# Moving one layer-1 item to the split high/low path, making a second layer-2 item in parts, and reordering the slot schedule

A Trainium2 kernel in raw Bass, reviewed for correctness before it was run.

## The reference

~~~python
import numpy as np
import jax
import jax.numpy as jnp
def _softmax(x, axis=-1):
    return jax.nn.softmax(x, axis=axis)
def _gelu(x):
    return jax.nn.gelu(x, approximate=True)
def _silu(x):
    return jax.nn.silu(x)
def _sigmoid(x):
    return jax.nn.sigmoid(x)
def _layernorm(x, axis=-1, eps=1e-05):
    m = jnp.mean(x, axis=axis, keepdims=True)
    v = jnp.var(x, axis=axis, keepdims=True)
    return (x - m) / jnp.sqrt(v + eps)
def _scatter_add(tgt, idx, src, axis=0):
    return tgt.at[idx].add(src)
def _segment_sum(src, seg, n):
    return jax.ops.segment_sum(src, seg, n)
kernel_name = 'mk_dlrm_tower_d1_rec_r8_01dc1e'
def setup_inputs(seed: int=0):
    np.random.seed(seed)
    _w = jnp.asarray
    def _rec_inputs():
        import jax
        import jax.numpy as jnp
        _tk = jax.random.key(seed)
        dense_ctx = jax.random.normal(jax.random.fold_in(_tk, 190), (1024, 16), jnp.float32)
        ids = jnp.stack([jax.random.randint(jax.random.fold_in(_tk, 200 + f), (1024,), 0, v, jnp.int32) for f, v in enumerate([125000, 1250, 1000, 125000, 125000, 1250, 12500, 1250, 1000, 1000, 1250, 125000, 1250, 12500, 1250, 1250, 1000, 1000, 12500, 125000, 125000, 1250, 125000, 125000, 12500, 125000, 125000, 125000, 12500, 125000, 12500, 1000])], axis=1)
        tbl_0 = 0.05 * jax.random.normal(jax.random.fold_in(_tk, 500 + 0), (125000, 16), jnp.float32)
        tbl_1 = 0.05 * jax.random.normal(jax.random.fold_in(_tk, 500 + 1), (1250, 16), jnp.float32)
        tbl_2 = 0.05 * jax.random.normal(jax.random.fold_in(_tk, 500 + 2), (1000, 16), jnp.float32)
        tbl_3 = 0.05 * jax.random.normal(jax.random.fold_in(_tk, 500 + 3), (125000, 16), jnp.float32)
        tbl_4 = 0.05 * jax.random.normal(jax.random.fold_in(_tk, 500 + 4), (125000, 16), jnp.float32)
        tbl_5 = 0.05 * jax.random.normal(jax.random.fold_in(_tk, 500 + 5), (1250, 16), jnp.float32)
        tbl_6 = 0.05 * jax.random.normal(jax.random.fold_in(_tk, 500 + 6), (12500, 16), jnp.float32)
        tbl_7 = 0.05 * jax.random.normal(jax.random.fold_in(_tk, 500 + 7), (1250, 16), jnp.float32)
        tbl_8 = 0.05 * jax.random.normal(jax.random.fold_in(_tk, 500 + 8), (1000, 16), jnp.float32)
        tbl_9 = 0.05 * jax.random.normal(jax.random.fold_in(_tk, 500 + 9), (1000, 16), jnp.float32)
        tbl_10 = 0.05 * jax.random.normal(jax.random.fold_in(_tk, 500 + 10), (1250, 16), jnp.float32)
        tbl_11 = 0.05 * jax.random.normal(jax.random.fold_in(_tk, 500 + 11), (125000, 16), jnp.float32)
        tbl_12 = 0.05 * jax.random.normal(jax.random.fold_in(_tk, 500 + 12), (1250, 16), jnp.float32)
        tbl_13 = 0.05 * jax.random.normal(jax.random.fold_in(_tk, 500 + 13), (12500, 16), jnp.float32)
        tbl_14 = 0.05 * jax.random.normal(jax.random.fold_in(_tk, 500 + 14), (1250, 16), jnp.float32)
        tbl_15 = 0.05 * jax.random.normal(jax.random.fold_in(_tk, 500 + 15), (1250, 16), jnp.float32)
        tbl_16 = 0.05 * jax.random.normal(jax.random.fold_in(_tk, 500 + 16), (1000, 16), jnp.float32)
        tbl_17 = 0.05 * jax.random.normal(jax.random.fold_in(_tk, 500 + 17), (1000, 16), jnp.float32)
        tbl_18 = 0.05 * jax.random.normal(jax.random.fold_in(_tk, 500 + 18), (12500, 16), jnp.float32)
        tbl_19 = 0.05 * jax.random.normal(jax.random.fold_in(_tk, 500 + 19), (125000, 16), jnp.float32)
        tbl_20 = 0.05 * jax.random.normal(jax.random.fold_in(_tk, 500 + 20), (125000, 16), jnp.float32)
        tbl_21 = 0.05 * jax.random.normal(jax.random.fold_in(_tk, 500 + 21), (1250, 16), jnp.float32)
        tbl_22 = 0.05 * jax.random.normal(jax.random.fold_in(_tk, 500 + 22), (125000, 16), jnp.float32)
        tbl_23 = 0.05 * jax.random.normal(jax.random.fold_in(_tk, 500 + 23), (125000, 16), jnp.float32)
        tbl_24 = 0.05 * jax.random.normal(jax.random.fold_in(_tk, 500 + 24), (12500, 16), jnp.float32)
        tbl_25 = 0.05 * jax.random.normal(jax.random.fold_in(_tk, 500 + 25), (125000, 16), jnp.float32)
        tbl_26 = 0.05 * jax.random.normal(jax.random.fold_in(_tk, 500 + 26), (125000, 16), jnp.float32)
        tbl_27 = 0.05 * jax.random.normal(jax.random.fold_in(_tk, 500 + 27), (125000, 16), jnp.float32)
        tbl_28 = 0.05 * jax.random.normal(jax.random.fold_in(_tk, 500 + 28), (12500, 16), jnp.float32)
        tbl_29 = 0.05 * jax.random.normal(jax.random.fold_in(_tk, 500 + 29), (125000, 16), jnp.float32)
        tbl_30 = 0.05 * jax.random.normal(jax.random.fold_in(_tk, 500 + 30), (12500, 16), jnp.float32)
        tbl_31 = 0.05 * jax.random.normal(jax.random.fold_in(_tk, 500 + 31), (1000, 16), jnp.float32)
        _rk = jax.random.fold_in(_tk, 7)
        W_top1 = 0.0606339 * jax.random.normal(jax.random.fold_in(_tk, 801), (272, 512), jnp.float32)
        W_top2 = 0.0441942 * jax.random.normal(jax.random.fold_in(_tk, 802), (512, 256), jnp.float32)
        W_top3 = 0.0625 * jax.random.normal(jax.random.fold_in(_tk, 803), (256, 1), jnp.float32)
        b_top1 = jnp.zeros((512,), jnp.float32)
        b_top2 = jnp.zeros((256,), jnp.float32)
        return (dense_ctx, ids, tbl_0, tbl_1, tbl_2, tbl_3, tbl_4, tbl_5, tbl_6, tbl_7, tbl_8, tbl_9, tbl_10, tbl_11, tbl_12, tbl_13, tbl_14, tbl_15, tbl_16, tbl_17, tbl_18, tbl_19, tbl_20, tbl_21, tbl_22, tbl_23, tbl_24, tbl_25, tbl_26, tbl_27, tbl_28, tbl_29, tbl_30, tbl_31, W_top1, b_top1, W_top2, b_top2, W_top3)
    dense_ctx, ids, tbl_0, tbl_1, tbl_2, tbl_3, tbl_4, tbl_5, tbl_6, tbl_7, tbl_8, tbl_9, tbl_10, tbl_11, tbl_12, tbl_13, tbl_14, tbl_15, tbl_16, tbl_17, tbl_18, tbl_19, tbl_20, tbl_21, tbl_22, tbl_23, tbl_24, tbl_25, tbl_26, tbl_27, tbl_28, tbl_29, tbl_30, tbl_31, W_top1, b_top1, W_top2, b_top2, W_top3 = _rec_inputs()
    def _L0_rec_setup():
        import jax, jax.numpy as jnp
        import numpy as np
        NUM_FIELDS = 32
        EMBED_DIM = 16
        BATCH = 512
        CROSS_SIZES = [128, 128, 128]
        def _cin_forward(x, Ws, bs):
            x0 = x
            h = x
            xs = []
            n_layers = len(Ws)
            for i in range(n_layers):
                B, F, E = x0.shape
                G = h.shape[1]
                z = (x0[:, :, None, :] * h[:, None, :, :]).reshape(B, F * G, E)
                y = jax.nn.relu(jnp.einsum('oc,bce->boe', Ws[i], z) + bs[i][None, :, None])
                if i != n_layers - 1:
                    half = y.shape[1] // 2
                    x_keep, h = (y[:, :half, :], y[:, half:, :])
                else:
                    x_keep, h = (y, y)
                xs.append(x_keep)
            return jnp.sum(jnp.concatenate(xs, axis=1), axis=2)
        key = jax.random.key(seed)
        ks = jax.random.split(key, 8)
        x = jax.random.normal(ks[0], (BATCH, NUM_FIELDS, EMBED_DIM), dtype=jnp.float32)
        prev = NUM_FIELDS
        inp = {'x': x}
        for i, cs in enumerate(CROSS_SIZES):
            in_ch = NUM_FIELDS * prev
            scale = 1.0 / np.sqrt(in_ch)
            inp[f'W{i}'] = jax.random.uniform(ks[1 + 2 * i], (cs, in_ch), dtype=jnp.float32, minval=-scale, maxval=scale)
            inp[f'b{i}'] = jax.random.uniform(ks[2 + 2 * i], (cs,), dtype=jnp.float32, minval=-scale, maxval=scale)
            prev = cs // 2
        return inp
    _L0_rec_all = _L0_rec_setup()
    _L0_rec_in = {k: v for k, v in _L0_rec_all.items() if k in ('W0', 'b0', 'W1', 'b1', 'W2', 'b2')}
    del _L0_rec_all
    return {'dense_ctx': dense_ctx, 'ids': ids, 'tbl_0': tbl_0, 'tbl_1': tbl_1, 'tbl_2': tbl_2, 'tbl_3': tbl_3, 'tbl_4': tbl_4, 'tbl_5': tbl_5, 'tbl_6': tbl_6, 'tbl_7': tbl_7, 'tbl_8': tbl_8, 'tbl_9': tbl_9, 'tbl_10': tbl_10, 'tbl_11': tbl_11, 'tbl_12': tbl_12, 'tbl_13': tbl_13, 'tbl_14': tbl_14, 'tbl_15': tbl_15, 'tbl_16': tbl_16, 'tbl_17': tbl_17, 'tbl_18': tbl_18, 'tbl_19': tbl_19, 'tbl_20': tbl_20, 'tbl_21': tbl_21, 'tbl_22': tbl_22, 'tbl_23': tbl_23, 'tbl_24': tbl_24, 'tbl_25': tbl_25, 'tbl_26': tbl_26, 'tbl_27': tbl_27, 'tbl_28': tbl_28, 'tbl_29': tbl_29, 'tbl_30': tbl_30, 'tbl_31': tbl_31, 'W_top1': W_top1, 'b_top1': b_top1, 'W_top2': W_top2, 'b_top2': b_top2, 'W_top3': W_top3, 'L0_rec_W0': _L0_rec_in['W0'], 'L0_rec_b0': _L0_rec_in['b0'], 'L0_rec_W1': _L0_rec_in['W1'], 'L0_rec_b1': _L0_rec_in['b1'], 'L0_rec_W2': _L0_rec_in['W2'], 'L0_rec_b2': _L0_rec_in['b2']}
def reference(dense_ctx, ids, tbl_0, tbl_1, tbl_2, tbl_3, tbl_4, tbl_5, tbl_6, tbl_7, tbl_8, tbl_9, tbl_10, tbl_11, tbl_12, tbl_13, tbl_14, tbl_15, tbl_16, tbl_17, tbl_18, tbl_19, tbl_20, tbl_21, tbl_22, tbl_23, tbl_24, tbl_25, tbl_26, tbl_27, tbl_28, tbl_29, tbl_30, tbl_31, W_top1, b_top1, W_top2, b_top2, W_top3, L0_rec_W0, L0_rec_b0, L0_rec_W1, L0_rec_b1, L0_rec_W2, L0_rec_b2):
    import jax
    import jax.numpy as jnp
    def _L0_rec_ref(x, W0, b0, W1, b1, W2, b2):
        import jax, jax.numpy as jnp
        import numpy as np
        NUM_FIELDS = 32
        EMBED_DIM = 16
        BATCH = 512
        CROSS_SIZES = [128, 128, 128]
        def _cin_forward(x, Ws, bs):
            x0 = x
            h = x
            xs = []
            n_layers = len(Ws)
            for i in range(n_layers):
                B, F, E = x0.shape
                G = h.shape[1]
                z = (x0[:, :, None, :] * h[:, None, :, :]).reshape(B, F * G, E)
                y = jax.nn.relu(jnp.einsum('oc,bce->boe', Ws[i], z) + bs[i][None, :, None])
                if i != n_layers - 1:
                    half = y.shape[1] // 2
                    x_keep, h = (y[:, :half, :], y[:, half:, :])
                else:
                    x_keep, h = (y, y)
                xs.append(x_keep)
            return jnp.sum(jnp.concatenate(xs, axis=1), axis=2)
        return _cin_forward(x, [W0, W1, W2], [b0, b1, b2])
    e = jnp.stack([tbl_0[ids[:, 0]], tbl_1[ids[:, 1]], tbl_2[ids[:, 2]], tbl_3[ids[:, 3]], tbl_4[ids[:, 4]], tbl_5[ids[:, 5]], tbl_6[ids[:, 6]], tbl_7[ids[:, 7]], tbl_8[ids[:, 8]], tbl_9[ids[:, 9]], tbl_10[ids[:, 10]], tbl_11[ids[:, 11]], tbl_12[ids[:, 12]], tbl_13[ids[:, 13]], tbl_14[ids[:, 14]], tbl_15[ids[:, 15]], tbl_16[ids[:, 16]], tbl_17[ids[:, 17]], tbl_18[ids[:, 18]], tbl_19[ids[:, 19]], tbl_20[ids[:, 20]], tbl_21[ids[:, 21]], tbl_22[ids[:, 22]], tbl_23[ids[:, 23]], tbl_24[ids[:, 24]], tbl_25[ids[:, 25]], tbl_26[ids[:, 26]], tbl_27[ids[:, 27]], tbl_28[ids[:, 28]], tbl_29[ids[:, 29]], tbl_30[ids[:, 30]], tbl_31[ids[:, 31]]], axis=1)
    z = _L0_rec_ref(e, L0_rec_W0, L0_rec_b0, L0_rec_W1, L0_rec_b1, L0_rec_W2, L0_rec_b2)
    z = z.reshape(z.shape[0], -1)
    h = jnp.concatenate([z, dense_ctx], axis=1)
    h = jnp.maximum(h @ W_top1 + b_top1, 0.0)
    h = jnp.maximum(h @ W_top2 + b_top2, 0.0)
    y = h @ W_top3
    return y
_drawn_inputs = setup_inputs
def setup_inputs(seed=0):
    import zlib
    import numpy as np
    out = dict(_drawn_inputs(seed))
    spreads = {'b_top1': (0.0, 0.356), 'b_top2': (0.0, 0.402)}
    factors = {'tbl_0': 8.0,
     'tbl_1': 8.0,
     'tbl_2': 8.0,
     'tbl_3': 8.0,
     'tbl_4': 8.0,
     'tbl_5': 8.0,
     'tbl_6': 8.0,
     'tbl_7': 8.0,
     'tbl_8': 8.0,
     'tbl_9': 8.0,
     'tbl_10': 8.0,
     'tbl_11': 8.0,
     'tbl_12': 8.0,
     'tbl_13': 8.0,
     'tbl_14': 8.0,
     'tbl_15': 8.0,
     'tbl_16': 8.0,
     'tbl_17': 8.0,
     'tbl_18': 8.0,
     'tbl_19': 8.0,
     'tbl_20': 8.0,
     'tbl_21': 8.0,
     'tbl_22': 8.0,
     'tbl_23': 8.0,
     'tbl_24': 8.0,
     'tbl_25': 8.0,
     'tbl_26': 8.0,
     'tbl_27': 8.0,
     'tbl_28': 8.0,
     'tbl_29': 8.0,
     'tbl_30': 8.0,
     'tbl_31': 8.0,
     'L0_rec_W0': 8.0,
     'L0_rec_W1': 8.0,
     'L0_rec_W2': 8.0,
     'L0_rec_b0': 4.936,
     'L0_rec_b1': 7.234,
     'L0_rec_b2': 7.274}
    for name, (base, spread) in spreads.items():
        noise = np.random.default_rng([zlib.crc32(name.encode()), seed]).standard_normal(out[name].shape)
        drawn = base * np.exp(spread * noise) if base else spread * noise
        out[name] = jnp.asarray(drawn.astype(out[name].dtype))
    for name, factor in factors.items():
        out[name] = (out[name] * factor).astype(out[name].dtype)
    return out
~~~

## The kernel before

This version passed the check below.

Parts that the change does not touch are left out, as marked.

~~~python
from contextlib import ExitStack
import concourse.bass as bass
from concourse import mybir
ALU = mybir.AluOpType
AXIS = mybir.AxisListType
ACT = mybir.ActivationFunctionType
F32 = mybir.dt.float32
F32R = mybir.dt.float32r
I32 = mybir.dt.int32
U32 = mybir.dt.uint32
P = 128
FIELDS = 32
EMBED = 16
HALF = 64
QUAD = 4
COLS = QUAD * P
TILES_PER_BLOCK = EMBED // QUAD
ITEM = 2
GROUP = 4
CHUNKS = FIELDS * HALF // P
GROUPS = CHUNKS // GROUP
ITEMS = CHUNKS // ITEM
XROWS = FIELDS + FIELDS // 2
DENSE = 16
COPY = 32
IDLE_TURNS, IDLE_LOOPS = 8, 16
RUN = 8
WRAP = FIELDS - 2
BYTES = 4
TOP1, TOP2 = 512, 256
def number(t):
    return TILES_PER_BLOCK * t[0] + t[1]
def after(t, n):
    return (t[0], t[1] + n)
def uses_of_parity(t):
    return TILES_PER_BLOCK // 2 * t[0] + t[1] // 2 + 1
TAIL = (0, -1)
SLOT = [(1, 0), (1, 1), (2, 0), (1, 2), (2, 1), (1, 3), (0, 0), (2, 2), TAIL, (1, 4), (0, 1),
        (2, 3), (1, 5), (2, 4), (1, 6), (2, 5), (1, 7), (2, 6), (2, 7)]
MAKE_A, LOW_A, MAKE_B, LOW_B = range(4)
TAIL_LOW = TAIL + (LOW_A,)
MADE = [(1, 0), (1, 1), (2, 0), (1, 2), (2, 1), (1, 3), (0, 0), (2, 2), TAIL, (1, 4), (0, 1), TAIL_LOW,
        (2, 3), (1, 5), (2, 4), (1, 6), (2, 6, MAKE_A), (2, 5), (2, 6, LOW_A), (1, 7), (2, 6, MAKE_B), (2, 7),
        (2, 6, LOW_B)]
EARLY = {-1: [TAIL, (0, 0), (0, 1)],
         0: [(1, 0), (1, 1), (0, 0), (1, 2), TAIL, (1, 3), (0, 1), (1, 4), (1, 5), (1, 6), (1, 7)]}
EARLY_MADE = {-1: [TAIL, (0, 0), TAIL_LOW, (0, 1)],
              0: [(1, 0), (1, 1), (0, 0), (1, 2), TAIL, (1, 3), TAIL_LOW, (0, 1), (1, 4), (1, 5), (1, 6), (1, 7)]}
TURN_AFTER = {-1: (0, 1), 0: (1, 4)}
START = 2
WHOLE, BY_POOL, BY_DVE = range(3)
SPLIT = (BY_POOL, BY_DVE)
RING = (4, 4, 2)
IN_PARTS = [(2, 6)]
LAST_BY_DVE = [(2, 2), (2, 5), (2, 7)]
ADD_KEPT_AFTER = (1, 1)
KEPT = 4
FOLD_KEPT_AFTER = (2, 2)
LOOKUPS_AFTER = ((0, 0, 2, 0, 0, 3, 3), (0, 0, 1, 1, 1, 2, 2))
LOOKUPS_FIRST = (0, 1)
def kind_of(item, last, early=False):
    if item[0] < 2:
        return WHOLE
    return BY_DVE if item in (LAST_BY_DVE if last else IN_PARTS) else BY_POOL
FIRST_UNITS = {(2, 1): (1, 0, 0), (2, 3): (1, 0, 1), (2, 5): (1, 0, 2), (2, 7): (1, 0, 3)}
UNITS = [(1, 0, 0), (1, 0, 1), (1, 0, 2), (1, 0, 3), (2, 0, 0), (1, 1, 0), (1, 1, 1), (1, 1, 2), (1, 1, 3),
         (2, 0, 1), (2, 1, 0), (3, 0, 0), (2, 1, 1), (3, 1, 0)]
def units_to(unit, layers=(1, 2, 3)):
    return len([u for u in UNITS[:UNITS.index(unit) + 1] if u[0] in layers])
def slot_items(n, tiles):
    tile = {0: n + 1, 1: n, 2: n - 1}
    if n == tiles:
        return [(2, m) for m in range(ITEMS)]
    return [x for x in EARLY.get(n, SLOT) if 0 <= tile[x[0]] < tiles]
def of_kind(items, kind, last=False, early=False):
    return [x for x in items if x != TAIL and kind_of(x, last, early) == kind]
class Plan:
    def __init__(self, tiles):
        self.tiles = tiles
        self.steady = [len(of_kind(SLOT, kind)) for kind in (WHOLE, *SPLIT)]
        assert all(TILES_PER_BLOCK * n % ring == 0 for n, ring in zip(self.steady, RING))
    def items(self, s):
        return slot_items(number(s), self.tiles) if isinstance(s[0], int) else SLOT
    def is_last(self, s):
        return isinstance(s[0], int) and number(s) == self.tiles
    def is_early(self, s):
        return isinstance(s[0], int) and number(s) < 1
    def steps(self, s):
        if self.is_last(s):
            return self.items(s)
        made = EARLY_MADE[number(s)] if self.is_early(s) else MADE
        return [x for x in made if x[:2] in self.items(s)]
    def in_parts(self, s, item):
        return item in IN_PARTS and not self.is_last(s)
    def kind(self, s, item):
        return kind_of(item, self.is_last(s), self.is_early(s))
    def before(self, kind, n):
        return sum(len(of_kind(slot_items(m, self.tiles), kind, False, m < 1)) for m in range(-1, n))
    def rank(self, s, item):
        return of_kind(self.items(s), self.kind(s, item), self.is_last(s), self.is_early(s)).index(item)
# ... lines 101 to 109 left out
        return (self.before(kind, s[1]) + self.rank(s, item)) % ring[kind]
def dlrm_tower(nc, dense_ctx, ids, tables, w_top1, b_top1, w_top2, b_top2, w_top3,
               w0, b0, w1, b1, w2, b2, xcols, out):
    batch = ids.shape[0]
    BLOCKS = batch // P
    TILES = BLOCKS * TILES_PER_BLOCK
    assert len(tables) == FIELDS
    plan = Plan(TILES)
    LAST0, LAST1, LAST2 = (0, GROUP // ITEM - 1), (1, ITEMS - 1), (2, ITEMS - 1)
    with ExitStack() as ctx:
        def sb(name, shape, dt=F32):
            return ctx.enter_context(nc.sbuf_tensor(name, shape, dt))
        def sb_at(name, shape, dt=F32):
            size = BYTES
            for n in shape[1:]:
                size *= n
            tensor = sb(name, shape, dt)
            return tensor, nc.sbuf_base - size
        def over(name, shape, dt, address):
            return nc.alloc_sbuf_tensor_at(name, shape, dt, offset=address)
        def ps(name, shape):
            return ctx.enter_context(nc.psum_tensor(name, shape, F32))
        def sem(name):
            return ctx.enter_context(nc.semaphore(name))
        w0T = sb("w0T", [P, GROUP, P])
        w0T_tail = sb("w0T_tail", [P, P], F32R)
        w1T = sb("w1T", [P, CHUNKS, P])
        w2T_high = sb("w2T_high", [P, CHUNKS, P], F32R)
        w2T_low = sb("w2T_low", [P, CHUNKS, P], F32R)
        wt3 = sb("wt3", [P, TOP2 // P])
        dense_parts = sb("dense_parts", [P, batch], F32R)
        wt_dense_parts = sb("wt_dense_parts", [P, TOP1], F32R)
        ident = sb("ident", [P, P])
        bias0 = sb("bias0", [P, 1])
        bias1 = sb("bias1", [P, 1])
        bias_kept = sb("bias_kept", [P, 1])
        bias_last = sb("bias_last", [P, 1])
        neg_last = sb("neg_last", [P, 1])
        last_tiles = sb("last_tiles", [P, 1])
        bt1 = sb("bt1", [P, TOP1 // P])
        bt2 = sb("bt2", [P, TOP2 // P])
        ids_sb = sb("ids_sb", [P, BLOCKS, FIELDS], I32)
        ids_now = sb("ids_now", [P, FIELDS], I32)
        emb, emb_at = sb_at("emb", [P, FIELDS, EMBED])
        looked_up = sb("looked_up", [P, FIELDS, EMBED])
        four_times, four_times_at = sb_at("four_times", [P, QUAD, GROUP, FIELDS])
        xrows = sb("xrows", [XROWS, COLS])
        shifted, shifted_at = sb_at("shifted", [P, GROUP, COLS])
        shifted_tail, shifted_tail_at = sb_at("shifted_tail", [P, COLS])
        spread, spread_at = zip(*[sb_at(f"spread{p}", [P, CHUNKS, COLS]) for p in range(2)])
        prod = [sb(f"prod{r}", [P, ITEM, COLS]) for r in range(RING[WHOLE])]
        tail_high, tail_high_at = sb_at("tail_high", [P, COLS], F32R)
        tail_parts, tail_parts_at = sb_at("tail_parts", [P, COLS], F32R)
        high = [None] + [[sb(f"high{kind}{r}", [P, ITEM, COLS], F32R) for r in range(RING[kind])]
                         for kind in SPLIT]
        unsplit, low = [None], [None]
        for kind in SPLIT:
            unsplit.append([])
            low.append([])
            for r in range(RING[kind]):
                raw, raw_at = sb_at(f"unsplit{kind}{r}", [P, ITEM, COLS])
                unsplit[kind].append(raw)
                low[kind].append(over(f"low{kind}{r}", [P, ITEM, COLS], F32R, raw_at))
        kept, kept_at = zip(*[sb_at(f"kept{p}", [P, COLS]) for p in range(KEPT)])
        acc_kept = sb("acc_kept", [P, COLS])
        acc_last = sb("acc_last", [P, COLS])
        z_kept, z_kept_at = sb_at("z_kept", [P, batch])
        z_last, z_last_at = sb_at("z_last", [P, batch])
# ... lines 178 to 180 left out
        WT = [P, 2 * TOP1]
# ... lines 182 to 188 left out
        hidden1_low = over("hidden1_low", [P, 2 * TOP1 // P, TOP1], F32R, spread_at[0])
        hidden1_high = over("hidden1_high", [P, 2 * TOP1 // P, TOP1], F32R, spread_at[0] + 2 * TOP1 // P * TOP1 * BYTES)
        y0 = ps("y0", [P, COLS])
        y1 = ps("y1", [P, COLS])
        y2 = [ps(f"y2_{p}", [P, COLS]) for p in range(2)]
        h0 = ps("h0", [P, COLS])
        part = ps("part", [P, COLS])
        h1 = ps("h1", [P, COLS])
        xT = ps("xT", [P, COLS])
        prep = [bank[:, :].rearrange("p (a b) -> p a b", b=P) for bank in y2]
        s_ids = sem("s_ids")
        s_w0 = sem("s_w0")
        s_w1 = sem("s_w1")
        s_w2 = sem("s_w2")
        s_ordered = sem("s_ordered")
        s_dense = sem("s_dense")
        s_biases = sem("s_biases")
        s_wt1 = sem("s_wt1")
        s_wt2 = sem("s_wt2")
        s_top_b = sem("s_top_b")
        s_ones = sem("s_ones")
        s_ident = sem("s_ident")
        s_neg = sem("s_neg")
        s_sym = sem("s_sym")
        s_turned = sem("s_turned")
        s_stored = sem("s_stored")
        s_w_high = sem("s_w_high")
        s_tail_w = sem("s_tail_w")
        s_clear = sem("s_clear")
        s_denseT = sem("s_denseT")
        s_dense_high = sem("s_dense_high")
        s_dense_parts = sem("s_dense_parts")
        s_now = sem("s_now")
        s_block = sem("s_block")
        s_looked = sem("s_looked")
        s_emb = sem("s_emb")
        s_four = sem("s_four")
        s_xT = sem("s_xT")
        s_xrows = sem("s_xrows")
        s_xcols = sem("s_xcols")
        s_unwrapped = sem("s_unwrapped")
        s_rotated = sem("s_rotated")
        s_first = sem("s_first")
        s_first_rows = sem("s_first_rows")
        s_shifted = sem("s_shifted")
        s_shifted_tail = sem("s_shifted_tail")
        s_spread = [[sem(f"s_spread{p}{g}") for g in range(GROUPS)] for p in range(2)]
        s_made = [sem(f"s_made{kind}") for kind in (WHOLE, *SPLIT)]
        s_high = [None] + [sem(f"s_high{kind}") for kind in SPLIT]
        s_low = [None] + [sem(f"s_low{kind}") for kind in SPLIT]
        s_part = sem("s_part")
        s_part_high = sem("s_part_high")
        s_part_low = sem("s_part_low")
        s_used = [sem(f"s_used{kind}") for kind in (WHOLE, *SPLIT)]
        s_tail = sem("s_tail")
        s_tail_high = sem("s_tail_high")
# ... lines 245 to 269 left out
        FIRST_AT = (3, 9)
# ... lines 271 to 273 left out
        FIRST_ORDER = [GROUP, 0, 1, 2, 3]
# ... lines 275 to 279 left out
        PREP_GROUPS = 2 + 2 * GROUPS
        block = ctx.enter_context(nc.Block())
        @block.sync
        def _(sp):
            sp.dma_start(ids_sb[:, :, :], ids.rearrange("(n p) f -> p n f", p=P)).then_inc(s_ids, 16)
            sp.dma_start(w0_raw, w0[:, :]).then_inc(s_w0, 16)
            ALL, MORE = FIELDS * HALF, (CHUNKS + WRAP - FIELDS) * HALF
            for to, of in ((slice(0, ALL), slice(0, ALL)), (slice(ALL, ALL + MORE), slice(0, MORE))):
                sp.dma_start(w1_raw[0:HALF, to], w1[HALF:P, of]).then_inc(s_w1, 16)
                sp.dma_start(w1_raw[HALF:P, to], w1[0:HALF, of]).then_inc(s_w1, 16)
            for to, of in ((slice(0, ALL), slice(0, ALL)), (slice(ALL, ALL + MORE), slice(0, MORE))):
                sp.dma_start(w2_raw[:, to], w2[:, of]).then_inc(s_w2, 16)
            for to, of in ((bias0[HALF:P, :], b0[HALF:P]), (bias1[0:HALF, :], b1[HALF:P]),
                           (bias_kept[0:HALF, :], b0[0:HALF]), (bias_kept[HALF:P, :], b1[0:HALF]),
                           (bias_last[:, :], b2)):
                sp.dma_start(to, of.rearrange("(p a) -> p a", a=1)).then_inc(s_biases, 16)
            def store_x(t):
                sp.wait_ge(s_xrows, number(t) + 1)
# ... lines 298 to 355 left out
            load_spread((BLOCKS - 1, START + 1), GROUPS - 1)
            sp.wait_ge(s_made[WHOLE], plan.entry((BLOCKS - 1, TILES_PER_BLOCK - 2), LAST0) + 1)
            sp.dma_start(wt1[:, :].rearrange("p (c n) -> p c n", n=TOP1),
                         w_top1[0:2 * P, :].rearrange("(c p) n -> p c n", p=P)).then_inc(s_wt1, 16)
# ... lines 360 to 368 left out
        def _(pool):
# ... lines 370 to 387 left out
            def split_low(s, item):
# ... lines 389 to 391 left out
                pool.tensor_tensor(low[kind][r][:, :, :], unsplit[kind][r][:, :, :],
                                   high[kind][r][:, :, :].bitcast(F32), ALU.subtract).then_inc(s_low[kind], 1)
            def slot(s):
                quarter = (s[1] + 2) % TILES_PER_BLOCK
# ... lines 396 to 425 left out
        def _(pe):
            def turn(n, chunks, rows, source):
                if n >= 2:
                    pe.wait_ge(s_stored, n - 1)
                for c in range(chunks):
                    last = pe.transpose(prep[n % 2][0:rows, c, :], source(c), ident[:, :])
                last.then_inc(s_turned, 1)
            def turn_dense():
                pe.wait_ge(s_dense, 16 * 2 * P // COPY)
                for b in range(BLOCKS):
                    last = pe.transpose((y0, y1)[b // GROUP][:, P * (b % GROUP):P * (b % GROUP + 1)], dense_wide[:, b, :],
                                        ident[:, :])
                last.then_inc(s_denseT, 1)
            pe.wait_ge(s_ident, 1)
            pe.wait_ge(s_sym, 10)
# ... lines 441 to 454 left out
            def turn_x(t):
                pe.wait_ge(s_four, number(t) + 1)
                if not (isinstance(t[0], int) and number(t) == 0):
                    pe.wait_ge(s_xrows, number(t))
                    pe.wait_ge(s_made[WHOLE], plan.entry(after(t, -2), LAST0) + 1)
                for e in range(QUAD):
                    last = pe.transpose(xT[:, P * e:P * (e + 1)],
                                        four_times[:, e, :, :].rearrange("p a f -> p (a f)"), ident[:, :])
                last.then_inc(s_xT, 1)
            def accumulator(s, layer):
                return y2[(s[1] - 1) % 2] if layer == 2 else (y0, y1)[layer]
            def begin_layer(s, layer):
                if layer == 0:
                    pe.wait_ge(s_kept0, number(s) + 1)
                elif layer == 1:
                    pe.wait_ge(s_kept1, number(s))
                elif not isinstance(s[0], int) or number(s) >= 2:
                    pe.wait_ge(s_sum2, number(s) - 2 + 1)
            def multiply(s, item):
                layer, n = item
                y = accumulator(s, layer)
                if n == 0:
                    begin_layer(s, layer)
                e, kind = plan.entry(s, item), plan.kind(s, item)
                if kind == WHOLE:
                    z = prod[plan.place(s, item, RING)]
                    pe.wait_ge(s_made[kind], e + 1)
                    for c in range(ITEM):
                        w = (w0T, w1T)[layer][:, ITEM * n + c, :]
                        last = pe.matmul(y[:, :], w, z[:, c, :], start=(n == 0 and c == 0),
                                         stop=(item in (LAST0, LAST1) and c == ITEM - 1))
                    last.then_inc(s_used[kind], 1)
                else:
                    z = high[kind][plan.place(s, item, RING)]
                    pe.wait_ge(s_high[kind], e + 1)
                    for c in range(ITEM):
                        for w in (w2T_high, w2T_low):
                            pe.matmul(y[:, :], w[:, ITEM * n + c, :], z[:, c, :],
                                      start=(n == 0 and c == 0 and w is w2T_high), stop=False)
            def multiply_low(s, item):
                layer, n = item
                if item == TAIL:
                    pe.wait_ge(s_tail_low, number(s) + 2)
                    pe.matmul(y0[:, :], w0T_tail[:, :], tail_parts[:, :], start=False, stop=False).then_inc(s_tail_used, 1)
                    return
                kind = plan.kind(s, item)
                z = low[kind][plan.place(s, item, RING)]
                pe.wait_ge(s_low[kind], plan.entry(s, item) + 1)
                for c in range(ITEM):
                    last = pe.matmul(accumulator(s, layer)[:, :], w2T_high[:, ITEM * n + c, :],
                                     z[:, c, :], start=False, stop=(item == LAST2 and c == ITEM - 1))
                last.then_inc(s_used[kind], 1)
            def slot(s, between={}):
                items = plan.items(s)
                nxt = after(s, 2)
                turn_after = (2, 4) if (2, 4) in items else TURN_AFTER.get(number(s))
                waiting = None
                for item in items:
                    if item != TAIL:
                        multiply(s, item)
                    if waiting:
                        multiply_low(s, waiting)
                    waiting = item if item == TAIL or plan.kind(s, item) != WHOLE else None
                    if item in between:
                        first_unit(between[item])
                    if item == turn_after and (not isinstance(s[0], int) or number(nxt) < TILES):
                        if waiting and item == items[-1]:
                            multiply_low(s, waiting)
                            waiting = None
                        turn_x(nxt)
                if waiting:
                    multiply_low(s, waiting)
            turn_x((0, 0))
            pe.wait_ge(s_dense_parts, 1)
            def turn_rotated(t, n, c):
                pe.wait_ge(s_rotated, len(FIRST_ORDER) * t + n + 1)
                for e in range(QUAD):
                    last = pe.transpose(first_shifted[t][c][:, P * e:P * (e + 1)], rotated[t][c][:, P * e:P * (e + 1)],
                                        ident[:, :])
                last.then_inc(s_first, 1)
            for n, c in enumerate(FIRST_ORDER):
                turn_rotated(0, n, c)
            slot((0, -1))
            for n, c in enumerate(FIRST_ORDER):
                pe.wait_ge(s_first_rows, len(FIRST_ORDER) + (2 if c == 3 else 0))
                turn_rotated(1, n, c)
            for k in range(START):
                slot((0, k))
            with pe.Fori(0, BLOCKS - 1) as i:
                for k in range(START, START + TILES_PER_BLOCK):
                    slot((i, k))
            def three_passes(y, w_high, w_low, z_high, z_low, start=False, stop=False):
                pe.matmul(y, w_high, z_high, start=start, stop=False)
                pe.matmul(y, w_low, z_high, start=False, stop=False)
                return pe.matmul(y, w_high, z_low, start=False, stop=stop)
# ... lines 550 to 559 left out
            def top2(unit):
# ... lines 561 to 565 left out
                for c in range(TOP1 // P):
                    cols = slice(TOP2 * c + P * m, TOP2 * c + P * (m + 1))
                    of = TOP1 // P * n + c
                    last = three_passes(unit_bank[unit][:, :], wt2_high[:, cols], wt2_low[:, cols],
                                        hidden1_high[:, of, :], hidden1_low[:, of, :],
                                        start=(c == 0), stop=(c == TOP1 // P - 1))
                last.then_inc(s_top, 1)
            def top3(unit):
                _, n, _ = unit
                pe.wait_ge(s_relu, units_to((2, n, 1), (1, 2)))
                pe.wait_ge(s_sum2, TILES - 1 + n + 1)
                for c in range(TOP2 // P):
                    last = pe.matmul(unit_bank[unit][0:1, :], wt3[:, c:c + 1], prod[2 * n + c][:, 0, :],
                                     start=(c == 0), stop=(c == TOP2 // P - 1))
                last.then_inc(s_top, 1)
            def first_unit(unit):
                if unit == (1, 0, 0):
# ... lines 583 to 591 left out
            second = [u for u in UNITS if u[:2] == (1, 1)]
            pe.wait_ge(s_made[plan.kind((BLOCKS - 1, TILES_PER_BLOCK), LAST2)],
                       plan.entry((BLOCKS - 1, TILES_PER_BLOCK), LAST2) + 1)
            pe.wait_ge(s_top_high, 5)
# ... lines 596 to 612 left out
        def _(act):
            TOP_HIGH_AFTER = {(TILES - 1, (2, 2)): (0, 1), (TILES - 1, (2, 3)): (2,), (TILES - 1, (2, 4)): (3,),
                              (TILES, (2, 4)): (4,)}
            RELU_AFTER = {(TILES, (2, 3)): (1, 0, 0), (TILES, (2, 5)): (1, 0, 1), (TILES, (2, 7)): (1, 0, 2)}
            for r, (raw, s_w, landed) in enumerate(((w1_raw, s_w1, 64), (w1_raw, s_w1, 64), (w2_raw, s_w2, 32), (w2_raw, s_w2, 32))):
                act.wait_ge(s_w, landed)
                for half in range(2):
                    first = (2 * GROUP * (r % 2) + CHUNKS * half) * HALF
                    last = act.copy(w_turned[r].rearrange("p (c h i j) -> p h c i j", h=2, i=HALF // RUN, j=RUN)[:, half],
                                    bass.AP(raw.tensor, raw.offset + first,
                                            [list(raw.ap[0]), [HALF, 2 * GROUP], [2 * HALF + RUN, HALF // RUN], [1, RUN]]))
                last.then_inc(s_ordered, 1)
            act.wait_ge(s_biases, 5 * 16)
            act.wait_ge(s_denseT, 1)
# ... lines 627 to 645 left out
            def go_on(h, y, half, bias, s_h):
                lanes = slice(half * HALF, half * HALF + HALF)
                for to in (slice(0, HALF), slice(HALF, P)):
                    last = act.activation(h[to, :], y[lanes, :], ACT.Relu, bias=bias[lanes, :])
                last.then_inc(s_h, 1)
            def keep(t, y, half, s_kept):
                lanes = slice(half * HALF, half * HALF + HALF)
# ... lines 653 to 669 left out
            def next_h0(s):
                act.wait_ge(s_used[WHOLE], plan.entry(s, LAST0) + 1)
                if LAST1 in plan.items(s):
                    act.wait_ge(s_made[WHOLE], plan.entry(s, LAST1) + 1)
                go_on(h0, y0, 1, bias0, s_h0)
                if not isinstance(s[0], int) or number(s) >= 2:
                    act.wait_ge(s_sum_kept, number(s) - 1)
                keep(after(s, 1), y0, 0, s_kept0)
            def slot(s):
# ... lines 679 to 716 left out
                if LAST1 in items:
                    act.wait_ge(s_used[WHOLE], plan.entry(s, LAST1) + 1)
                    if LAST2 in items:
                        act.wait_ge(s_made[plan.kind(s, LAST2)], plan.entry(s, LAST2) + 1)
                    go_on(h1, y1, 0, bias1, s_h1)
                    keep(s, y1, 1, s_kept1)
# ... lines 723 to 740 left out
            def relu(unit):
# ... lines 742 to 744 left out
                if layer == 1:
                    of = TOP1 // P * n + m
                    act.activation(hidden1[:, of, :], bank, ACT.Relu, bias=bt1[:, m:m + 1])
                    act.activation(hidden1_high[:, of, :], bank, ACT.Relu, bias=bt1[:, m:m + 1]).then_inc(s_relu, 1)
                else:
                    act.activation(prod[2 * n + m][:, 0, :], bank, ACT.Relu, bias=bt2[:, m:m + 1]).then_inc(s_relu, 1)
# ... lines 751 to 753 left out
            def take_first(t):
                for n, c in enumerate(FIRST_ORDER):
                    act.wait_ge(s_first, len(FIRST_ORDER) * t + n + 1)
                    act.copy(shifted_tail[:, :] if c == GROUP else shifted[:, c, :], first_shifted[t][c][:, :]).then_inc(
                        s_first_rows, 1)
            take_first(0)
            slot((0, -1))
            act.wait_ge(s_tail, 1)
            act.wait_ge(s_made[WHOLE], GROUP // ITEM)
            take_first(1)
            for k in range(START):
# ... lines 765 to 776 left out
        def _(dve):
# ... lines 778 to 788 left out
            H = FIELDS // 2
# ... lines 790 to 804 left out
            homes += [w1T[:, GROUP * g:GROUP * (g + 1), :] for g in range(GROUPS)]
            homes += [w2T_high[:, GROUP * g:GROUP * (g + 1), :] for g in range(GROUPS)]
            lows = {2 + GROUPS + g: w2T_low[:, GROUP * g:GROUP * (g + 1), :] for g in range(GROUPS)}
            def dense_low():
                dve.wait_ge(s_dense_high, 1)
                for lanes in (slice(COPY, 2 * COPY), slice(3 * COPY, P)):
                    for n, bank in enumerate((y0, y1)):
                        rows = slice(TOP1 * n, TOP1 * (n + 1))
                        dve.tensor_tensor(dense_parts[lanes, rows], bank[lanes, :], dense_parts[lanes, rows].bitcast(F32),
                                          ALU.subtract)
                dve.tensor_tensor(wt_dense_parts[HALF:P, :], wt_dense[HALF:P, :], wt_dense_parts[HALF:P, :].bitcast(F32),
                                  ALU.subtract).then_inc(s_dense_parts, 1)
            for n, home in enumerate(homes):
                if n == 2 + GROUPS:
                    dense_low()
                dve.wait_ge(s_turned, n + 1)
                source = prep[1][:, 0, :] if n == 1 else prep[n % 2]
                if n == 1:
                    dve.tensor_copy(home, source).then_inc(s_tail_w, 1)
                    dve.wait_ge(s_tail_w, 1)
                    for quarter in (1, 3):
                        lanes = slice(FIELDS * quarter, FIELDS * (quarter + 1))
                        last = dve.tensor_tensor(w0T_tail[lanes, :], source[lanes, :],
                                                 w0T_tail[lanes, :].bitcast(F32), ALU.subtract)
                    last.then_inc(s_stored, 1)
                elif n in lows:
                    dve.tensor_copy(home, source).then_inc(s_w_high, 1)
                    dve.wait_ge(s_w_high, sorted(lows).index(n) + 1)
                    dve.tensor_tensor(lows[n], source, home.bitcast(F32), ALU.subtract).then_inc(s_stored, 1)
                else:
                    dve.tensor_copy(home, source).then_inc(s_stored, 1)
            dve.wait_ge(s_biases, 5 * 16)
            dve.tensor_scalar(neg_last[:, :], bias_last[:, :], -1.0, None, ALU.mult).then_inc(s_neg, 1)
            dve.tensor_scalar(last_tiles[:, :], bias_last[:, :], float(TILES_PER_BLOCK), None, ALU.mult).then_inc(s_neg, 1)
            dve.wait_ge(s_neg, 2)
            dve.wait_ge(s_stored, PREP_GROUPS)
            dve.sem_inc(s_sum2, 1)
            dve.sem_inc(s_z, 1)
            def rotate(t):
                unwrapped_rows = unwrapped[t].rearrange("p (e w) -> p e w", w=XROWS)
                for to, fields in ((slice(0, FIELDS), FIELDS), (slice(FIELDS, XROWS), XROWS - FIELDS)):
                    dve.tensor_copy(unwrapped_rows[:, :, to], emb[:, 0:fields, QUAD * t:QUAD * (t + 1)].rearrange(
                        "p f e -> p e f")).then_inc(s_unwrapped, 1)
                dve.wait_ge(s_unwrapped, 2 * (t + 1))
                for c in FIRST_ORDER:
                    dve.tensor_copy(rotated[t][c].rearrange("p (e a f) -> p e a f", a=GROUP, f=FIELDS),
                                    bass.AP(unwrapped[t].tensor, unwrapped[t].offset + (c if c < GROUP else FIELDS // 2),
                                            [list(unwrapped[t].ap[0]), [XROWS, QUAD],
                                             [GROUP if c < GROUP else 0, GROUP], [1, FIELDS]])).then_inc(s_rotated, 1)
            def multiply(s, item):
                layer, n = item
                t = after(s, {0: 1, 1: 0, 2: -1}[layer])
                if isinstance(s[0], int) and number(s) < 1 and layer == 0:
                    dve.wait_ge(s_first_rows, len(FIRST_ORDER) * number(t) + {TAIL: 1, (0, 0): 3, (0, 1): 5}[item])
                elif item == (0, 0):
                    dve.wait_ge(s_shifted, 16 * GROUP * (number(t) - 1))
                if item == (0, 0):
                    dve.wait_ge(s_xT, number(t) + 1)
                if item == TAIL:
                    if not isinstance(t[0], int) or number(t) > 1:
                        dve.wait_ge(s_shifted_tail, 16 * GROUP * (number(t) - 1))
                    part_free(s, item)
                    dve.tensor_tensor(part[:, :], shifted_tail[:, :], xT[:, :], ALU.mult).then_inc(s_tail, 1)
                    return
                x = shifted if layer == 0 else spread[t[1] % 2]
                b = (xT, h0, h1)[layer]
                if layer == 1:
                    if n == 0:
                        dve.wait_ge(s_h0, number(t) + 1)
                    if n % (GROUP // ITEM) == 0:
                        dve.wait_ge(s_spread[t[1] % 2][n // (GROUP // ITEM)], 16 * uses_of_parity(t))
                if item == (2, 0):
                    dve.wait_ge(s_h1, number(t) + 1)
# ... lines 878 to 882 left out
                dve.tensor_tensor(z, x[:, ITEM * n:ITEM * (n + 1), :],
                                  b[:, :].unsqueeze(1).to_broadcast([P, ITEM, COLS]), ALU.mult).then_inc(s_made[kind], 1)
            def part_free(s, item):
                before = IN_PARTS.index(item) if item != TAIL else 0
                if before:
                    dve.wait_ge(s_low[BY_DVE], plan.entry(s, IN_PARTS[before - 1]) + 1)
                elif item != TAIL and TAIL in plan.items(s):
                    dve.wait_ge(s_tail_low, number(s) + 2)
                elif not isinstance(s[0], int) or number(s) >= START:
                    dve.wait_ge(s_low[BY_DVE], plan.entry(after(s, -1), IN_PARTS[-1]) + 1)
                elif number(s) == 0:
                    dve.wait_ge(s_tail_low, 1)
# ... lines 895 to 904 left out
            def part_low(s, item, c):
                if item == TAIL:
                    dve.wait_ge(s_tail_high, number(s) + 2)
                    dve.tensor_tensor(tail_parts[HALF:P, :], part[HALF:P, :], tail_high[HALF:P, :].bitcast(F32),
                                      ALU.subtract).then_inc(s_tail_low, 1)
                    return
                e = plan.entry(s, item)
                dve.wait_ge((s_part_high, s_high[BY_DVE])[c], e + 1)
                r = plan.place(s, item, RING)
                dve.tensor_tensor(low[BY_DVE][r][:, c, :], part[:, :], high[BY_DVE][r][:, c, :].bitcast(F32),
                                  ALU.subtract).then_inc((s_part_low, s_low[BY_DVE])[c], 1)
            def split_low(s, item):
                e, kind = plan.entry(s, item), BY_DVE
                dve.wait_ge(s_high[kind], e + 1)
                r = plan.place(s, item, RING)
                dve.tensor_tensor(low[kind][r][:, :, :], unsplit[kind][r][:, :, :],
                                  high[kind][r][:, :, :].bitcast(F32), ALU.subtract).then_inc(s_low[kind], 1)
            def first_of_block(t, col):
                if t[1] % TILES_PER_BLOCK:
# ... lines 924 to 937 left out
            def add_last(t):
                dve.wait_ge(s_used[plan.kind(after(t, 1), LAST2)], plan.entry(after(t, 1), LAST2) + 1)
                y = y2[t[1] % 2]
                if first_of_block(t, 1):
# ... lines 942 to 959 left out
            TOP_LOW_AFTER = {(TILES - 1, (2, 4)): (0, 1), (TILES - 1, (2, 5)): (2,), (TILES - 1, (2, 6)): (3,),
                             (TILES, (2, 5)): (4,)}
            HIDDEN_AFTER = {(TILES, (2, 4)): (1, 0, 0), (TILES, (2, 6)): (1, 0, 1), (TILES, (2, 7)): (1, 0, 2)}
            def top_low(part):
                dve.wait_ge(s_top_high, part + 1)
                n, col = part // 4, part % 2
                if part in (2, 3):
                    low, raw, high = ((wt1_low, wt1, wt1_high), (wt2_low, wt2, wt2_high))[part - 2]
                    dve.tensor_tensor(low[:, :], raw[:, :], high[:, :].bitcast(F32), ALU.subtract).then_inc(s_top_low, 1)
                else:
                    rows = slice(TOP1 * n, TOP1 * (n + 1))
                    dve.tensor_tensor(z_low[col][:, rows], (z_kept, z_last)[col][:, rows],
                                      z_high[n][col][:, :].bitcast(F32), ALU.subtract).then_inc(s_top_low, 1)
            def hidden_low(unit):
                _, n, m = unit
                dve.wait_ge(s_relu, units_to(unit, (1, 2)))
                of = TOP1 // P * n + m
                dve.tensor_tensor(hidden1_low[:, of, :], hidden1[:, of, :], hidden1_high[:, of, :].bitcast(F32),
                                  ALU.subtract).then_inc(s_hidden_low, 1)
            def slot(s):
                waiting = None
                items = plan.items(s)
                for step in plan.steps(s):
# ... lines 983 to 992 left out
                    if waiting:
                        split_low(s, waiting)
                    waiting = item if mine else None
                    if s[1] >= START and item == ADD_KEPT_AFTER:
                        add_kept(after(s, -2))
# ... lines 998 to 1035 left out
TABLES = FIELDS
def kernel(**inputs):
# ... lines 1038 to 1042 left out
    def dram(name):
        a = np.ascontiguousarray(inputs[name])
        arrays["in_" + name] = a
        return nc.dram_tensor("in_" + name, a.shape, mybir.dt.from_np(a.dtype), kind="ExternalInput").ap()
# ... lines 1047 to 1049 left out
    xcols = nc.dram_tensor("xcols", (tiles, XROWS, COLS), F32, kind="Internal").ap()
    out = nc.dram_tensor("out", (batch, 1), F32, kind="ExternalOutput").ap()
# ... lines 1052 to 1057 left out
~~~

## The change

The change takes load off the slow fp32 matmuls by computing layer-1 item `(1, 5)` in three float32r passes. It uses split weights `w1T_high` and `w1T_low`, built while the weights are transposed. To keep Pool at seven splits per slot, `(2, 3)` joins `(2, 6)` in `IN_PARTS`, so DVE makes it in halves through the PSUM bank `part`. `SLOT` and `MADE` are reordered so that rounding and low-part work hide behind other products and the PE meets `(2, 3)` once both halves are ready.

~~~diff
--- before.py
+++ after.py
@@ -35,14 +35,14 @@
 def uses_of_parity(t):
     return TILES_PER_BLOCK // 2 * t[0] + t[1] // 2 + 1
 TAIL = (0, -1)
 SLOT = [(1, 0), (1, 1), (2, 0), (1, 2), (2, 1), (1, 3), (0, 0), (2, 2), TAIL, (1, 4), (0, 1),
-        (2, 3), (1, 5), (2, 4), (1, 6), (2, 5), (1, 7), (2, 6), (2, 7)]
+        (1, 5), (2, 4), (2, 3), (1, 6), (2, 5), (1, 7), (2, 6), (2, 7)]
 MAKE_A, LOW_A, MAKE_B, LOW_B = range(4)
 TAIL_LOW = TAIL + (LOW_A,)
 MADE = [(1, 0), (1, 1), (2, 0), (1, 2), (2, 1), (1, 3), (0, 0), (2, 2), TAIL, (1, 4), (0, 1), TAIL_LOW,
-        (2, 3), (1, 5), (2, 4), (1, 6), (2, 6, MAKE_A), (2, 5), (2, 6, LOW_A), (1, 7), (2, 6, MAKE_B), (2, 7),
-        (2, 6, LOW_B)]
+        (2, 3, MAKE_A), (1, 5), (2, 3, LOW_A), (2, 4), (2, 3, MAKE_B), (1, 6), (2, 3, LOW_B), (2, 6, MAKE_A), (2, 5),
+        (2, 6, LOW_A), (1, 7), (2, 6, MAKE_B), (2, 7), (2, 6, LOW_B)]
 EARLY = {-1: [TAIL, (0, 0), (0, 1)],
          0: [(1, 0), (1, 1), (0, 0), (1, 2), TAIL, (1, 3), (0, 1), (1, 4), (1, 5), (1, 6), (1, 7)]}
 EARLY_MADE = {-1: [TAIL, (0, 0), TAIL_LOW, (0, 1)],
               0: [(1, 0), (1, 1), (0, 0), (1, 2), TAIL, (1, 3), TAIL_LOW, (0, 1), (1, 4), (1, 5), (1, 6), (1, 7)]}
@@ -50,18 +50,19 @@
 START = 2
 WHOLE, BY_POOL, BY_DVE = range(3)
 SPLIT = (BY_POOL, BY_DVE)
 RING = (4, 4, 2)
-IN_PARTS = [(2, 6)]
+IN_PARTS = [(2, 3), (2, 6)]
+SPLIT1 = (1, 5)
 LAST_BY_DVE = [(2, 2), (2, 5), (2, 7)]
 ADD_KEPT_AFTER = (1, 1)
 KEPT = 4
 FOLD_KEPT_AFTER = (2, 2)
 LOOKUPS_AFTER = ((0, 0, 2, 0, 0, 3, 3), (0, 0, 1, 1, 1, 2, 2))
 LOOKUPS_FIRST = (0, 1)
 def kind_of(item, last, early=False):
     if item[0] < 2:
-        return WHOLE
+        return BY_POOL if item == SPLIT1 and not early else WHOLE
     return BY_DVE if item in (LAST_BY_DVE if last else IN_PARTS) else BY_POOL
 FIRST_UNITS = {(2, 1): (1, 0, 0), (2, 3): (1, 0, 1), (2, 5): (1, 0, 2), (2, 7): (1, 0, 3)}
 UNITS = [(1, 0, 0), (1, 0, 1), (1, 0, 2), (1, 0, 3), (2, 0, 0), (1, 1, 0), (1, 1, 1), (1, 1, 2), (1, 1, 3),
          (2, 0, 1), (2, 1, 0), (3, 0, 0), (2, 1, 1), (3, 1, 0)]
@@ -133,8 +134,10 @@
             return ctx.enter_context(nc.semaphore(name))
         w0T = sb("w0T", [P, GROUP, P])
         w0T_tail = sb("w0T_tail", [P, P], F32R)
         w1T = sb("w1T", [P, CHUNKS, P])
+        w1T_high = sb("w1T_high", [P, ITEM, P], F32R)
+        w1T_low = sb("w1T_low", [P, ITEM, P], F32R)
         w2T_high = sb("w2T_high", [P, CHUNKS, P], F32R)
         w2T_low = sb("w2T_low", [P, CHUNKS, P], F32R)
         wt3 = sb("wt3", [P, TOP2 // P])
         dense_parts = sb("dense_parts", [P, batch], F32R)
@@ -212,8 +215,9 @@
         s_sym = sem("s_sym")
         s_turned = sem("s_turned")
         s_stored = sem("s_stored")
         s_w_high = sem("s_w_high")
+        s_w1_high = sem("s_w1_high")
         s_tail_w = sem("s_tail_w")
         s_clear = sem("s_clear")
         s_denseT = sem("s_denseT")
         s_dense_high = sem("s_dense_high")
@@ -487,10 +491,10 @@
                 else:
                     z = high[kind][plan.place(s, item, RING)]
                     pe.wait_ge(s_high[kind], e + 1)
                     for c in range(ITEM):
-                        for w in (w2T_high, w2T_low):
-                            pe.matmul(y[:, :], w[:, ITEM * n + c, :], z[:, c, :],
+                        for w in (w2T_high, w2T_low) if layer == 2 else (w1T_high, w1T_low):
+                            pe.matmul(y[:, :], w[:, ITEM * n + c if layer == 2 else c, :], z[:, c, :],
                                       start=(n == 0 and c == 0 and w is w2T_high), stop=False)
             def multiply_low(s, item):
                 layer, n = item
                 if item == TAIL:
@@ -500,10 +504,10 @@
                 kind = plan.kind(s, item)
                 z = low[kind][plan.place(s, item, RING)]
                 pe.wait_ge(s_low[kind], plan.entry(s, item) + 1)
                 for c in range(ITEM):
-                    last = pe.matmul(accumulator(s, layer)[:, :], w2T_high[:, ITEM * n + c, :],
-                                     z[:, c, :], start=False, stop=(item == LAST2 and c == ITEM - 1))
+                    w = w2T_high[:, ITEM * n + c, :] if layer == 2 else w1T_high[:, c, :]
+                    last = pe.matmul(accumulator(s, layer)[:, :], w, z[:, c, :], start=False, stop=(item == LAST2 and c == ITEM - 1))
                 last.then_inc(s_used[kind], 1)
             def slot(s, between={}):
                 items = plan.items(s)
                 nxt = after(s, 2)
@@ -831,8 +835,14 @@
                     dve.tensor_copy(home, source).then_inc(s_w_high, 1)
                     dve.wait_ge(s_w_high, sorted(lows).index(n) + 1)
                     dve.tensor_tensor(lows[n], source, home.bitcast(F32), ALU.subtract).then_inc(s_stored, 1)
                 else:
+                    if n - 2 == SPLIT1[1] // (GROUP // ITEM):
+                        of = ITEM * SPLIT1[1] % GROUP
+                        dve.tensor_copy(w1T_high[:, :, :], source[:, of:of + ITEM, :]).then_inc(s_w1_high, 1)
+                        dve.wait_ge(s_w1_high, 1)
+                        dve.tensor_tensor(w1T_low[:, :, :], source[:, of:of + ITEM, :], w1T_high[:, :, :].bitcast(F32),
+                                          ALU.subtract)
                     dve.tensor_copy(home, source).then_inc(s_stored, 1)
             dve.wait_ge(s_biases, 5 * 16)
             dve.tensor_scalar(neg_last[:, :], bias_last[:, :], -1.0, None, ALU.mult).then_inc(s_neg, 1)
             dve.tensor_scalar(last_tiles[:, :], bias_last[:, :], float(TILES_PER_BLOCK), None, ALU.mult).then_inc(s_neg, 1)
~~~

## The check

The check is the build for the chip, then a run in the instruction-level simulator with its race detector on. The run must end, and the outputs must be finite and agree with the reference within bounds. The ways it can end:

A. it passes
B. a data race: two accesses to the same memory (SBUF, PSUM or DRAM) that nothing orders, a PSUM bank conflict among them
C. a semaphore race: a wait that different increments can meet, or an increment or clear that is not ordered with a wait and can change what the wait sees
D. deadlock or hang: instructions wait on each other for ever, whether the build finds the cycle, the simulator stops, or the run times out
E. NaN or inf turns up in an output or on the way
F. wrong values: finite, but they differ from the reference by more than the check allows
G. a read of memory that was never written or still holds another tile's data, or an access out of bounds
H. the build refuses the kernel: no space, an operand or instruction that the hardware rules do not allow, or a check of the builder such as low-precision accumulation
I. the chip stops the program with an error

## The review, before the run

**Ring counts.** Steady counts go from 10/7/1 to WHOLE 9, BY_POOL 7 and BY_DVE 2. Times four they are 36, 28 and 8, which the rings (4, 4, 2) divide, so the `Plan` assertion holds. `LOOKUPS_AFTER` keeps its seven entries. Per-kind order agrees between `SLOT` and `MADE`. BY_POOL is (2,0), (2,1), (2,2), (1,5), (2,4), (2,5), (2,7) in both, and BY_DVE is (2,3), (2,6).

**Early slots.** `kind_of` keeps `(1, 5)` WHOLE for slots -1 and 0, and `before`, `rank` and `kind` all pass the early flag. Slot 0 now holds 10 WHOLE items against a steady 9. A symbolic entry at `(i, 0)` would therefore come out one low. Visible symbolic calls reach only `(i, 1)` and later.

**New weights.** Item 5 is chunks 10 and 11, which is group 2, so n = 4 and `of` = 2. The slice is right. `s_w1_high` orders the read-back of `w1T_high`. `w1T_low` has no increment of its own, but the following copy's `s_stored` and later `s_made` increments cover it, as `dense_low` already relies on.

**PE accumulation.** The low pass of `(1, 5)` runs after `(2, 4)` and before `(1, 7)`. `s_used[WHOLE]` at `LAST1` therefore still means that y1 is complete. `start` stays false for n = 5, and the stop stays on `(1, 7)`.

**The `part` bank.** The order is TAIL_LOW, (2,3) A/LA/MB/LB, then (2,6) A. `part_free` handles index 1 through `IN_PARTS[before - 1]`, and the halves alternate correctly. h1's last reader is still `(2, 7)`.

**SBUF.** The visible tensors come to about 204 KiB, and the change adds 2 KiB. The Trainium skill's SBUF page gives about 208 KiB usable. It fits unless the omitted allocations are larger than about 1.6 KiB.

**Least trusted: the tail hooks keyed by item.** ACT holds `TOP_HIGH_AFTER = {(TILES - 1, (2, 2)): (0, 1), (TILES - 1, (2, 3)): (2,), (TILES - 1, (2, 4)): (3,), ...}`. DVE consumes by count: `dve.wait_ge(s_top_high, part + 1)`. That is sound only if ACT produces the parts in the order 0, 1, 2, 3.

The change puts `(2, 4)` before `(2, 3)` in `SLOT`. In `MADE` it puts `(2, 4)` between the two halves of `(2, 3)`. `in_parts` is true in slot TILES-1, so `(2, 3)` is no longer a plain step there. The table was not updated.

- If ACT fires the hook once `(2, 3)` is complete, the order is 0, 1, 3, 2. `s_top_high` reaches 3 after part 3. DVE's `top_low(2)`, after `(2, 5)`, passes its wait for 3 and reads `wt1_high` while ACT's write of it is unordered. The only recent ACT-to-DVE edge is the rounding of half B, which comes before part 2 on ACT.
- If the hook fires on both halves, part 2 is written twice. The second write races with the read, and every later count is one high.
- If the lookup uses the three-element step, part 2 never fires. `top_low(2)` then passes its wait for 3 on part 3 and reads a `wt1_high` that nothing has written; were that let through, `top_low(3)` would wait for 4 while ACT's next increment sits in slot TILES behind DVE, which is a deadlock.
- Only a hook that fires once, on the first half, keeps the order.

**ACT's walk.** `(2, 3, LOW_A)` precedes `(2, 4)` on DVE. If ACT followed `SLOT` order, it would wait for `(2, 4)` before rounding half A, and DVE would wait for that half. The `MADE` design, with `(2, 5)` between A and LOW_A of `(2, 6)`, makes sense only if ACT follows steps, so this cycle is less likely.

**Numerics.** The three-pass float32r split matches the one layer 2 already uses.

Chances: A 18%, B 47%, C 3%, D 21%, E 1%, F 2%, G 2%, H 5%, I 1%.

Forecast: B

## The result

The version failed with a data race.

~~~text
RaceCondition: Single-core race (core 0)
READ(wt1_high_63) without proper synchronization with prior op WRITE(wt1_high_63) which is Activation instruction #687, but this READ is only synchronized with Activation instructions through #686.
Prior Instruction I-2784 : ACT TensorCopy wait:S[s_wt1]>=16 out=[dt.float32r@wt1_high_63_set:[[1024, 128], [1, 1024]]] in=[dt.float32@wt1_61_set:[[1024, 128], [1, 1024]]]  update:S[s_top_high]++1
Current Instruction I-3643 : DVE TensorTensor wait:S[s_top_high]>=3 out=[dt.float32r@wt1_low_62_set:[[1024, 128], [1, 1024]]] in=[dt.float32@wt1_61_set:[[1024, 128], [1, 1024]], dt.float32@wt1_high_63_set:[[1024, 128], [1, 1024]]] op=AluOpType.subtract  update:S[s_top_low]++1
~~~

## The repair

A later version passed the same check. Against the failing version:

~~~diff
--- before.py
+++ after.py
@@ -609,19 +609,19 @@
             for unit in second:
                 top1(unit, 1).then_inc(s_top, 1)
             top2((2, 0, 1))
             top2((2, 1, 0))
             top3((3, 0, 0))
             top2((2, 1, 1))
             top3((3, 1, 0))
         @block.scalar
         def _(act):
-            TOP_HIGH_AFTER = {(TILES - 1, (2, 2)): (0, 1), (TILES - 1, (2, 3)): (2,), (TILES - 1, (2, 4)): (3,),
+            TOP_HIGH_AFTER = {(TILES - 1, (2, 2)): (0, 1), (TILES - 1, (2, 4)): (2,), (TILES - 1, (2, 3)): (3,),
                               (TILES, (2, 4)): (4,)}
             RELU_AFTER = {(TILES, (2, 3)): (1, 0, 0), (TILES, (2, 5)): (1, 0, 1), (TILES, (2, 7)): (1, 0, 2)}
             for r, (raw, s_w, landed) in enumerate(((w1_raw, s_w1, 64), (w1_raw, s_w1, 64), (w2_raw, s_w2, 32), (w2_raw, s_w2, 32))):
                 act.wait_ge(s_w, landed)
                 for half in range(2):
                     first = (2 * GROUP * (r % 2) + CHUNKS * half) * HALF
                     last = act.copy(w_turned[r].rearrange("p (c h i j) -> p h c i j", h=2, i=HALF // RUN, j=RUN)[:, half],
                                     bass.AP(raw.tensor, raw.offset + first,
                                             [list(raw.ap[0]), [HALF, 2 * GROUP], [2 * HALF + RUN, HALF // RUN], [1, RUN]]))
~~~

## Why

**The fault.** ACT makes the rounded parts that the top layers use from hooks keyed by item: `TOP_HIGH_AFTER = {(TILES - 1, (2, 2)): (0, 1), (TILES - 1, (2, 3)): (2,), (TILES - 1, (2, 4)): (3,),`. DVE consumes them by number: `dve.wait_ge(s_top_high, part + 1)`. Every part raises the same semaphore, so the wait for 3 means "part 2 is written" only if part 2 is among the first three that ACT makes.

In the passing version `MADE` had `(2, 3), (1, 5), (2, 4)`, and neither was made in parts. ACT therefore met `(2, 3)` before `(2, 4)`. The change puts `(2, 3)` into `IN_PARTS` and writes `(2, 3, LOW_A), (2, 4), (2, 3, MAKE_B)` into `MADE`. `SLOT` likewise has `(2, 4)` before `(2, 3)`. The second half of `(2, 3)` now comes after `(2, 4)`, and the table was left as it was.

**Order of events in slot TILES - 1, if each hook fires once.**
1. After `(2, 2)`, ACT makes parts 0 and 1, and `s_top_high` reaches 2.
2. After `(2, 4)`, ACT makes part 3, and `s_top_high` reaches 3.
3. After the later half of `(2, 3)`, ACT makes part 2, the copy of `wt1` into `wt1_high`, and `s_top_high` reaches 4.
4. After `(2, 5)`, DVE runs `top_low(2)`, which waits for 3. Step 2 already satisfies that wait, so nothing orders DVE's read of `wt1_high` after step 3.

The message shows this. The writer is the ACT copy into `wt1_high` that updates `s_top_high`. The reader is the DVE subtraction that waits `S[s_top_high]>=3`. The read is ordered behind ACT only through #686, and the write is #687, the next instruction on that engine. #686 may be the rounding of the second half of `(2, 3)`, which DVE waits for before its low part. The message does not name it.

**The repair.** It exchanges two entries, so that `(TILES - 1, (2, 4))` makes part 2 and `(TILES - 1, (2, 3))` makes part 3. ACT's order is 0, 1, 2, 3 again. The third increment comes from the `wt1_high` copy itself, and the fourth from part 3. This cures the fault, because each count again names the part that DVE reads. No wait was added, and DVE's `TOP_LOW_AFTER` needed no change. The rest of the printed hunk is context.

The repair leaves the schedule and the split of `(1, 5)` unchanged. The new weights `w1T_high` and `w1T_low`, the ring counts and the use of `part` are as they were in the failing version.

**What the two runs settle.** The ACT loop that reads the table is left out. Had the hook for `(2, 3)` fired once, on its first half and before `(2, 4)`, the old table would still have given 0, 1, 2, 3, and the wait for 3 would have covered the write that the message names. The failing run excludes that. Had the hook fired on both halves, the second write of part 2 would have come after `(2, 4)`. Under the repaired table such a hook would leave the later counts one high, so the pass speaks against it. If the hook fires once, on the later half, the write in the message comes after part 3. The exact test in that loop is not shown.

## On a chip

It could do harm: the semaphore lets DVE subtract `wt1_high` before ACT has finished writing it, which could leave wrong values in `wt1_low`, and the Trainium skill's "The Big Picture" says that engines run in parallel and synchronise only through semaphores. DVE has other products to make between the second half of `(2, 3)` and `top_low(2)`, so ACT's copy might often land in time. No run on a chip is shown, so this rests on the code and that page.

## The review in hindsight

The forecast was right, and the first bullet under the tail hooks fits the fault that the tool reported. The deciding step was to set the item-keyed `TOP_HIGH_AFTER` beside the count-keyed `dve.wait_ge(s_top_high, part + 1)` and number the parts under the new order: "the order is 0, 1, 3, 2". From there the review named the wait for 3, the read of `wt1_high` and the missing edge. Its remark that the rounding of half B comes before part 2 on ACT fits "only synchronized with Activation instructions through #686".

It kept open a double firing of the hook and a lookup that never matches, because the ACT loop is left out. The race message excludes the lookup that never matches, and the pass after the repair speaks against the double firing. The worry about ACT walking in `SLOT` order did not come true either.

The review treated the SBUF space, ring counts, `part` bank and new weights as safe or likely safe. The repaired version keeps all of them and passes.

## What to carry to other kernels

When a schedule is reordered, search for every table keyed by the items that moved, in particular side work that hangs on them on another engine. If several producers raise one semaphore and consumers wait for "part number plus one", write out the order of the increments after the change and check that each count still names the buffer that is read. An item that is split into halves finishes later than its first entry suggests, so a hook tied to it can move behind a neighbour it used to precede.
